# A change to a kernel

A Trainium2 kernel in raw Bass. Each change is traced through the code before it is run; then its result is given, and at the end why.

## The inputs

From the reference program:

~~~python
kernel_name = 'mk_perceiver_d2_seqx_r4_3369b1'
~~~

The reference program's inputs, by name, type and shape:

~~~text
x: float32 [2, 256, 256]
ctx_768: float32 [2, 4096, 192]
L0_xattn_Wq: float32 [256, 1024]
L0_xattn_Wk: float32 [192, 1024]
L0_xattn_Wv: float32 [192, 1024]
L0_xattn_Wo: float32 [1024, 256]
L0_xattn_bo: float32 [256]
L0_xattn_q_down: float32 [256, 32]
L0_xattn_q_up: float32 [32, 1024]
L0_xattn_q_alpha: float32 [1]
L0_xattn_k_down: float32 [192, 32]
L0_xattn_k_up: float32 [32, 1024]
L0_xattn_k_alpha: float32 [1]
L0_xattn_v_down: float32 [192, 32]
L0_xattn_v_up: float32 [32, 1024]
L0_xattn_v_alpha: float32 [1]
L0_xattn_o_down: float32 [1024, 32]
L0_xattn_o_up: float32 [32, 256]
L0_xattn_o_alpha: float32 [1]
L0_xattn_Wk_ipa: float32 [192, 1024]
L0_xattn_Wv_ipa: float32 [192, 1024]
L0_attn_W_in: float32 [1288, 256]
L0_attn_b_in: float32 [1288]
L0_attn_conv_w: float32 [768, 4]
L0_attn_conv_b: float32 [768]
L0_attn_dt_bias: float32 [8]
L0_attn_A_log: float32 [8]
L0_attn_D: float32 [8]
L0_attn_norm_w: float32 [512]
L0_attn_W_out: float32 [256, 512]
L0_attn_b_out: float32 [256]
L0_ffn_gate_w: float32 [8, 256]
L0_ffn_w_gate: float32 [8, 128, 256]
L0_ffn_w_up: float32 [8, 128, 256]
L0_ffn_w_down: float32 [8, 256, 128]
L1_xattn_Wq: float32 [256, 256]
L1_xattn_bq: float32 [256]
L1_xattn_Wk: float32 [192, 256]
L1_xattn_bk: float32 [256]
L1_xattn_Wv: float32 [192, 256]
L1_xattn_bv: float32 [256]
L1_xattn_Wo: float32 [256, 256]
L1_xattn_bo: float32 [256]
L1_xattn_ln_gamma: float32 [256]
L1_xattn_ln_beta: float32 [256]
L1_attn_w_q: float32 [256, 256]
L1_attn_w_k: float32 [256, 256]
L1_attn_w_v: float32 [256, 256]
L1_attn_w_o: float32 [256, 256]
L1_ffn_gate_w: float32 [8, 256]
L1_ffn_beta: float32 [8]
L1_ffn_gate_proj_w: float32 [8, 256, 512]
L1_ffn_up_proj_w: float32 [8, 256, 512]
L1_ffn_down_proj_w: float32 [8, 512, 256]
L1_ffn_shared_gate_w: float32 [1, 256, 512]
L1_ffn_shared_up_w: float32 [1, 256, 512]
L1_ffn_shared_down_w: float32 [1, 512, 256]
~~~

## The kernel

This version passes the check below. Parts that the changes do not touch are left out, as marked.

~~~python
from contextlib import ExitStack
import numpy as np
import concourse.bass as bass
from concourse import mybir
from concourse.alu_op_type import AluOpType as ALU
F32 = mybir.dt.float32
F32R = mybir.dt.float32r
U32 = mybir.dt.uint32
ACT = mybir.ActivationFunctionType
AX = mybir.AxisListType.X
P = 128
B = 2
L = 256
D = 256
T = B * L
TT = T // P
# ... lines 17 to 23 left out
class Core:
    def __init__(self, nc, ctx, args):
# ... lines 26 to 28 left out
        self.ident = self.sbuf(ctx, "ident", [P, P])
        self.ones = self.sbuf(ctx, "ones", [P, P])
        self.psum = ctx.enter_context(nc.psum_tensor("psum_banks", [P, 8, BANK], F32))
    def sbuf(self, ctx, name, shape, dtype=F32, side=None):
        return ctx.enter_context(self.nc.sbuf_tensor(self.unused(name), shape, dtype, side=side or "left"))
    def sem(self, ctx, name, lasting=False):
        semaphore = (self.program if lasting else ctx).enter_context(self.nc.semaphore(self.unused(name)))
        if not lasting:
            assert semaphore.num not in self.counted, "a semaphore that hasn't been cleared since its last use"
            self.counted.add(semaphore.num)
        return semaphore
    def clear_semaphores(self):
# ... lines 41 to 43 left out
        with self.nc.Block() as block:
            @block.gpsimd
            def _(pool):
                for first, last in zip(firsts, lasts):
# ... lines 48 to 54 left out
def setup(core, meanwhile):
    nc = core.nc
    with ExitStack() as ctx:
        x_in = core.sem(ctx, "x_in")
        zeroed = core.sem(ctx, "zeroed")
        with nc.Block() as block:
# ... lines 61 to 67 left out
            def _(pool):
                pool.memset(core.ident[:, :], 0.0).then_inc(zeroed, 1)
                pool.memset(core.ones[:, :], 1.0)
                pool.wait_ge(zeroed, 1)
                pool.affine_select(out=core.ident[:, :], in_=core.ident[:, :], compare_op=ALU.not_equal, fill=1.0,
                                   base=0, pattern=[[-1, P]], channel_multiplier=1)
def layernorm_transposed(core, xnT, tag, meanwhile=None):
    nc, psum = core.nc, core.psum
    with ExitStack() as ctx:
# ... lines 77 to 88 left out
        with nc.Block() as block:
# ... lines 90 to 116 left out
            def _(pe):
                for t in range(TT):
                    pe.wait_ge(xn_ready, t + 1)
                    for c in range(DC):
                        last = pe.transpose(psum[:, c, t * P:(t + 1) * P], xn[:, t, c * P:(c + 1) * P],
                                            core.ident[:, :])
# ... lines 123 to 159 left out
def l0_weights(core, w_parts, s, wk, wv, parts_stored):
    nc, psum = core.nc, core.psum
    wq, raw, up, down, alpha = s.wq, s.raw, s.up, s.down, s.alpha
    with ExitStack() as ctx:
# ... lines 164 to 173 left out
        with nc.Block() as block:
# ... lines 175 to 180 left out
            def _(pe):
                for semaphore, count in s.loads:
                    pe.wait_ge(semaphore, count)
                for i in range(6):
                    last = pe.transpose(psum[0:RANK, i // 4, i % 4 * P:(i % 4 + 1) * P], down[:, i, :], core.ident[:, :])
# ... lines 186 to 224 left out
def l0_queries(core, wq, xnT, qT, last, tokens):
    nc, psum = core.nc, core.psum
    with ExitStack() as ctx:
        q_done = core.sem(ctx, "q_done")
        q_kept = core.sem(ctx, "q_kept")
        with nc.Block() as block:
            @block.sync
            def _(sp):
                for dst, src in last.pairs:
                    sp.dma_start(dst, src).then_inc(last.arrived, 16)
                for step in range(tokens.SLOTS):
                    tokens.start(sp, step)
# ... lines 237 to 272 left out
def l0_last_weights_and_context(core, last, qT, p_ipaT, parts_stored, first_w, tokens, started, cA_hi, cA_lo, cB):
    nc, psum = core.nc, core.psum
    HK = H0 * IPA
    G, SLOTS, STEPS_C = tokens.G, tokens.SLOTS, tokens.STEPS
    tok, wA, wB = last.tok, last.wA, last.wB
    with ExitStack() as ctx:
# ... lines 279 to 284 left out
        top = core.sbuf(ctx, "s_ipa_max", [P, TT * H0])
# ... lines 286 to 303 left out
        with nc.Block() as block:
            @block.sync
            def _(sp):
# ... lines 307 to 310 left out
                for i in range(started, STEPS_C):
                    if i >= SLOTS:
                        sp.wait_ge(turned, i - SLOTS + 1)
                    tokens.start(sp, i)
# ... lines 315 to 318 left out
            def _(pe):
                def turn(i):
                    pe.wait_ge(tokens.arrived[i % SLOTS], 32 * (i // SLOTS + 1))
# ... lines 322 to 324 left out
                    turn_tokens(pe, core, 2 * (i % 2), tokens.tok[:, i % SLOTS, :, :]).then_inc(turned, 1)
                pe.wait_ge(last.arrived, 16 * len(last.pairs))
                pe.transpose(psum[:, 4, 0:B * IPA], tok[:, 0:P], core.ident[0:B * IPA, 0:B * IPA])
                pe.transpose(psum[0:CB, 4, B * IPA:2 * B * IPA], tok[:, P:CD],
                             core.ident[0:B * IPA, 0:B * IPA]).then_inc(tok_turned, 1)
                turn(0)
# ... lines 331 to 337 left out
                turn(1)
                pe.wait_ge(k_ready, 4)
                for b in range(B):
# ... lines 341 to 344 left out
                    turn(2 + b)
                for t in range(TT):
                    pe.wait_ge(sT_kept, t // 2 + 1)
                    done = pe.transpose(psum[:, 4, t * HK:(t + 1) * HK], sT[:, t * P:(t + 1) * P], core.ident[0:HK, 0:HK])
                done.then_inc(s_done, 1)
                for i in range(4, STEPS_C - 1):
                    turn(i)
                pe.wait_ge(soft, 5)
                for t in range(TT):
                    done = pe.transpose(psum[0:HK, 5, t * P:(t + 1) * P],
                                        e[:, t * H0:(t + 1) * H0, :].rearrange("p h k -> p (h k)"), core.ident[:, :])
                done.then_inc(p_turned, 1)
                turn(STEPS_C - 1)
            @block.vector
            def _(dve):
# ... lines 360 to 389 left out
                dve.tensor_reduce(top[:, :], sp, AX, ALU.max).then_inc(soft, 1)
                dve.wait_ge(soft, 1)
                dve.tensor_tensor(s[:, :, :], sp, top[:, :, None].to_broadcast([P, TT * H0, IPA]),
# ... lines 393 to 444 left out
def turn_tokens(pe, core, bank, tok):
    for g in range(4):
        for w in range(2):
            last = pe.transpose(core.psum[:, bank + w, g * P:(g + 1) * P], tok[:, g, w * P:(w + 1) * P], core.ident[:, :])
# ... lines 449 to 454 left out
        self.core, self.b = core, b
# ... lines 456 to 458 left out
        rows = slice(step * self.G * P, (step + 1) * self.G * P)
# ... lines 460 to 462 left out
FIRST_STEP = -1
LAST_STEP = UNITS * STEPS
# ... lines 465 to 478 left out
def steps_of_pieces():
    first, second, top, behind = ({g: [] for g in range(FIRST_STEP, LAST_STEP)} for _ in range(4))
    for m in range(1, UNITS):
        for c in range(CHUNKS):
            if (m, c) != (1, 0):
                second[key_step(m, c)].append(("keys", m, c))
            for i in range(2):
                top[max_step(m, c, i)].append(("max", m, c, i))
# ... lines 487 to 493 left out
    return first, second, top, behind
# ... lines 495 to 500 left out
def l0_attention(core, keep, late, first_w, cA_hi, cA_lo, cB, qT, p_ipaT):
# ... lines 502 to 507 left out
    first, second, top, behind = steps_of_pieces()
    in_bank0 = [("keys", 1, 0)] + [p for g in range(FIRST_STEP, LAST_STEP) for p in first[g] + second[g] + behind[g]]
    before_in_bank0 = dict(zip(in_bank0, [("keys", 0, CHUNKS - 2)] + in_bank0))
    wide = nc.dram_tensor("ctx_second_wide", (N, 2 * P), F32, kind="Internal").ap()
    with ExitStack() as ctx:
# ... lines 513 to 518 left out
        neg_max = core.sbuf(ctx, "neg_max", [P, 4])
# ... lines 520 to 525 left out
        sem = lambda n: core.sem(ctx, n)
# ... lines 527 to 570 left out
        with nc.Block() as block:
# ... lines 572 to 669 left out
            def _(dve):
# ... lines 671 to 705 left out
                def maxima(m):
                    dve.wait_ge(m_read, (m + 1) * CHUNKS * 2)
                    dve.tensor_reduce(neg_max[:, :], part_max[:, :, :, :].rearrange("p h t c -> p (h t) c"), AX,
# ... lines 709 to 768 left out
                for g in range(FIRST_STEP, LAST_STEP):
# ... lines 770 to 774 left out
                    for piece in top[g][:1] + second[g] + top[g][1:] if maximum_first(g) else second[g] + top[g]:
# ... lines 776 to 797 left out
            def _(pe):
# ... lines 799 to 806 left out
                def prepare(piece, alone=False):
# ... lines 808 to 849 left out
                    if kind in ("turn_a", "turn_b"):
                        c, part = piece[2], cA_lo if kind == "turn_a" else cB
                        pe.wait_ge(tok_in[c % 4], (c // 4 + 1) * 32)
                        for g in range(CHUNK // P):
                            tile = slice(c * CHUNK + g * P, c * CHUNK + (g + 1) * P)
                            last = pe.transpose(psum[:, bank, g * P:(g + 1) * P], part[:, tile].bitcast(F32), core.ident[:, :])
                        last.then_inc(turned, 1)
                def spread_maxima(m):
                    pe.wait_ge(max_ready, m + 1)
                    for i in range(2):
                        for h in range(2):
                            at = 2 * h + i
                            last = pe.matmul(psum[rows(h), 1, i * P:(i + 1) * P], neg_max[:, at:at + 1].to_broadcast([P, HD0]),
                                             core.ident[:, :], start=True, stop=True, tile_position=(0, HD0 * h))
# ... lines 864 to 918 left out
                def output_part(step):
                    ident = core.ident
                    if 1 <= step <= 8:
                        pe.wait_ge(o_kept, step)
                    if step in (0, 1):
                        if step == 0:
                            pe.wait_ge(wo_in, 16 * len(o.wo_pairs))
                        for i in range(4):
                            last = pe.transpose(psum[0:RANK, 0, i * P:(i + 1) * P], o.down[:, 4 * step + i, :], ident[:, :])
# ... lines 928 to 933 left out
                    if step == 6:
                        pe.wait_ge(ipa_in, 16 * len(o.ipa_pairs))
                        pe.transpose(psum[:, 0, 0:B * IPA], o.tok[:, 0:P], ident[0:B * IPA, 0:B * IPA])
                        pe.transpose(psum[0:CB, 0, B * IPA:2 * B * IPA], o.tok[:, P:CD],
                                     ident[0:B * IPA, 0:B * IPA]).then_inc(o_turned, 1)
# ... lines 939 to 972 left out
                for g in range(FIRST_STEP, LAST_STEP):
# ... lines 974 to 988 left out
                    for piece in top[g][:1]:
# ... lines 990 to 992 left out
                    for piece in top[g][1:]:
# ... lines 994 to 1002 left out
def l0_cross_attention(core, keep):
# ... lines 1004 to 1006 left out
    with ExitStack() as attention, ExitStack() as late:
# ... lines 1008 to 1011 left out
        with ExitStack() as early:
# ... lines 1013 to 1017 left out
            tokens = ContextLoads(core, early, 0)
# ... lines 1019 to 1022 left out
            l0_queries(core, w_qkv.wq, xnT, qT, last, tokens)
            l0_last_weights_and_context(core, last, qT, p_ipaT, parts_stored, first_w, tokens, tokens.SLOTS, cA_hi, cA_lo, cB)
# ... lines 1025 to 1034 left out
def turned_weights(core, items, tag, loads):
    nc, psum = core.nc, core.psum
    with ExitStack() as ctx:
        turned = core.sem(ctx, tag + "_w_turned")
        kept = [core.sem(ctx, f"{tag}_w_kept{i}") for i in range(2)]
        with nc.Block() as block:
            @block.tensor
            def _(pe):
                for semaphore, count in loads:
                    pe.wait_ge(semaphore, count)
                for i, (src, dst) in enumerate(items):
# ... lines 1046 to 1048 left out
                    pe.transpose(psum[0:cols, i % 8, 0:rows], src, core.ident[0:rows, 0:rows]).then_inc(turned, 1)
            @block.scalar
            def _(act):
                for i, (src, dst) in enumerate(items):
# ... lines 1053 to 1057 left out
            def _(dve):
                for i, (src, dst) in enumerate(items):
# ... lines 1060 to 1063 left out
def start_loads(core, ctx, pairs, tag):
# ... lines 1065 to 1078 left out
    return [(semaphore, 16 * len(lot)) for semaphore, lot in zip(arrived, lots)]
# ... lines 1080 to 1173 left out
def ssm_scan(core, s):
    nc, psum = core.nc, core.psum
    UNITS = B * SH
    with ExitStack() as ctx:
# ... lines 1178 to 1197 left out
        with nc.Block() as block:
# ... lines 1199 to 1213 left out
            def _(pe):
# ... lines 1215 to 1220 left out
                for t in range(TT):
                    if t >= 2:
                        pe.wait_ge(x_ready, t - 1)
                    for c in range(XT):
                        last = pe.transpose(psum[:, 2 + t % 2, c * P:(c + 1) * P], s.xbc[:, c, t * P:(t + 1) * P],
                                            core.ident[:, :])
# ... lines 1227 to 1387 left out
def l0_state_space(core, s):
    with ExitStack() as ctx:
# ... lines 1390 to 1398 left out
        items = [(s.w_in[:, t, c * P:(c + 1) * P], s.w_inT[:, c, t * P:(t + 1) * P])
                 for t in range(full) for c in range(DC)]
        items += [(s.w_in[0:SH, full, c * P:(c + 1) * P], s.w_inT[:, c, full * P:DPROJ]) for c in range(DC)]
        items += [(s.w_out[:, r, c * P:(c + 1) * P], s.w_outT[:, c, r * P:(r + 1) * P])
                  for r in range(DC) for c in range(XT)]
        turned_weights(core, items, "ssm", s.loads)
# ... lines 1405 to 1409 left out
def route(core, xnT, gate_w, beta, top, weight, tag):
    nc, psum = core.nc, core.psum
    with ExitStack() as ctx:
# ... lines 1413 to 1420 left out
        index_f = core.sbuf(ctx, tag + "_index_f", [P, TT, top])
        e = core.sbuf(ctx, tag + "_exp_logit", [P, TT, EX])
        sigmoid = core.sbuf(ctx, tag + "_sigmoid", [P, TT, EX])
        chosen = core.sbuf(ctx, tag + "_chosen", [P, top, TT, EX])
# ... lines 1425 to 1436 left out
        with nc.Block() as block:
# ... lines 1438 to 1447 left out
            def _(pe):
                pe.wait_ge(gate_in, loads)
                for c in range(DC):
                    last = pe.transpose(psum[:, 0, c * EX:(c + 1) * EX], gate[:, c * P:(c + 1) * P],
                                        core.ident[0:EX, 0:EX])
# ... lines 1453 to 1464 left out
            def _(dve):
# ... lines 1466 to 1488 left out
                dve.tensor_copy(index_f[:, :, :], index[:, :, 0:top]).then_inc(index_ready, 1)
# ... lines 1490 to 1494 left out
                for k in range(top):
                    for t in range(TT):
                        out = weight[:, t, :] if top == 1 else chosen[:, k, t, :]
                        dve.scalar_tensor_tensor(out, number[:, :], index_f[:, t, k:k + 1], sigmoid[:, t, :],
                                                 ALU.is_equal, ALU.mult).then_inc(picked, 1)
                if top == 2:
                    dve.wait_ge(picked, top * TT)
# ... lines 1502 to 1512 left out
def l0_mixture(core, s):
    nc, psum, a = core.nc, core.psum, core.args
    with ExitStack() as ctx:
# ... lines 1516 to 1519 left out
        items = []
        for e in range(EX):
            items += [(s.raw[:, k, e, c * P:(c + 1) * P], gate_upT[:, e, k, c, :]) for k in range(2) for c in range(DC)]
            items += [(s.raw_down[:, e, c, :], downT[:, e, c * P:(c + 1) * P]) for c in range(DC)]
        turned_weights(core, items, "moe0", s.loads)
        layernorm_transposed(core, xnT, "moe0")
        route(core, xnT, a["L0_ffn_gate_w"], None, 1, weight, "moe0")
        with ExitStack() as late:
# ... lines 1528 to 1540 left out
            with nc.Block() as block:
                @block.tensor
                def _(pe):
                    for t in range(TT):
                        last = pe.transpose(psum[0:EX, 0, t * P:(t + 1) * P], weight[:, t, :], core.ident[:, :])
                    last.then_inc(turned, 1)
                    pe.wait_ge(weightT_ready, 1)
                    def spread_weight(e):
                        if e >= 1:
                            pe.wait_ge(xs_ready, e)
                        pe.matmul(psum[:, 1, :], core.ident[0:EX, e:e + 1].to_broadcast([EX, P]), weightT[:, :],
# ... lines 1552 to 1614 left out
def fetch_expert(s, engine, slot, sources, at):
    for dst, src, k in zip((s.w_gu[:, slot, 0], s.w_gu[:, slot, 1], s.wd[:, slot]), sources, (DC, DC, MT)):
# ... lines 1617 to 1777 left out
H1, HD1 = 16, 16
GROUP = 4
GROUPS = H1 // GROUP
GD = GROUP * HD1
VW = HD1 + 1
HEAD_PAIRS = H1 // 2
SCALE1 = HD1 ** -0.5
NORM_EPS = 1e-12
def l1x_queries(core, s):
    nc, psum = core.nc, core.psum
    with ExitStack() as ctx:
# ... lines 1789 to 1795 left out
        q_hi = core.sbuf(ctx, "q1_normed_hi", [P, TT, H1, HD1], F32R)
        qn = core.sbuf(ctx, "q1_parts", [P, TT, H1, 4, HD1])
# ... lines 1798 to 1806 left out
        with nc.Block() as block:
            @block.tensor
            def _(pe):
# ... lines 1810 to 1814 left out
                for t in range(TT):
                    pe.wait_ge(qn_ready, 2 * t + 2)
                    for pair in range(HEAD_PAIRS):
                        last = pe.transpose(psum[:, pair, t * P:(t + 1) * P],
                                            qn[:, t, 2 * pair:2 * pair + 2, :, :].rearrange("p h a d -> p (h a d)"),
                                            core.ident[:, :])
# ... lines 1821 to 1825 left out
            def _(dve):
# ... lines 1827 to 1836 left out
                for t in range(TT):
                    dve.tensor_scalar(q_hi[:, t, :, :], s.Qp[:, t, :].rearrange("p (h d) -> p h d", d=HD1),
                                      norm[:, t:t + 1], None, ALU.mult).then_inc(q_hi_ready, 1)
                for t in range(TT):
                    dve.wait_ge(q_hi_ready, t + 1)
                    dve.tensor_copy(qn[:, t, :, 0:2, :],
                                    q_hi[:, t, :, None, :].bitcast(F32).to_broadcast([P, H1, 2, HD1])).then_inc(qn_ready, 1)
                    dve.scalar_tensor_tensor(qn[:, t, :, 2, :], s.Qp[:, t, :].rearrange("p (h d) -> p h d", d=HD1),
# ... lines 1845 to 1847 left out
                for pair in range(0, HEAD_PAIRS, 2):
                    dve.tensor_copy(s.q_parts[:, pair, :], psum[:, pair, :])
            @block.scalar
            def _(act):
# ... lines 1852 to 1857 left out
                for pair in range(1, HEAD_PAIRS, 2):
# ... lines 1859 to 1890 left out
def l1x_keys_values(core, b, s, keys, values, inv_norm, k_ready):
    nc, psum = core.nc, core.psum
    G = 4
    with ExitStack() as ctx:
# ... lines 1895 to 1900 left out
        sem = lambda n: core.sem(ctx, n)
# ... lines 1902 to 1916 left out
        with nc.Block() as block:
            @block.gpsimd
            def _(pool):
                pool.memset(values[:, :, :, :, HD1], 1.0)
# ... lines 1921 to 1942 left out
            def _(pe):
                passes = ((0, cA_hi), (1, cA_hi), (0, cA_lo), (2, cB), (3, cB))
                def turn(c, slot, i):
# ... lines 1946 to 1975 left out
                def chunk(c, slot, after, first=False):
                    project_keys(c, slot)
                    if after:
                        turn(c + 1, *after)
# ... lines 1980 to 1983 left out
                turn(0, 0, 0)
# ... lines 1985 to 1993 left out
            def _(act):
# ... lines 1995 to 2000 left out
                def keys_hi(c, d):
                    act.wait_ge(k_done, c * 2 + d + 1)
                    for half in range(2):
                        rows = slice(GD * half, GD * (half + 1))
# ... lines 2005 to 2026 left out
            def _(dve):
# ... lines 2028 to 2037 left out
                def keys_lo(c, d):
                    for half in range(2):
                        rows, other = slice(GD * half, GD * (half + 1)), slice(GD * (1 - half), GD * (2 - half))
# ... lines 2041 to 2045 left out
                def keep_values(c):
                    for half in range(2):
                        dve.wait_ge(v_done, c * 2 + half + 1)
                        for j in range(2):
                            last = dve.tensor_tensor(
                                values[:, :, bass.ds(c * G + 2 * half + j, 1), :, 0:HD1].rearrange("p g a h d -> p (g a) h d"),
                                psum[:, 4 + half, j * D:(j + 1) * D].rearrange("p (g h d) -> p g h d", h=GROUP, d=HD1),
                                s.bv[:, :].rearrange("p (g h d) -> p g h d", h=GROUP, d=HD1), ALU.add)
# ... lines 2054 to 2080 left out
def load_key_pairs(sp, s, keys, g, half, k_ready):
    cols = slice(half * HT * P, (half + 1) * HT * P)
    for r in range(GROUP):
        hi, lo = GD * (g % 2) + HD1 * r, GD * (1 - g % 2) + HD1 * r
        for i, row in enumerate((hi, lo, hi)):
            to = GD * (r % 2) + HD1 * i
            sp.dma_start(s.k_pairs[to:to + HD1, half, r // 2, :].bitcast(F32),
                         keys[row:row + HD1, g, cols].bitcast(F32)).then_inc(k_ready[half], 16)
def l1x_attention(core, b, s, keys, inv_norm, k_ready):
# ... lines 2090 to 2092 left out
    with ExitStack() as ctx:
        probs = core.sbuf(ctx, "probs1", [P, 4, GROUP, L])
        sem = lambda n: core.sem(ctx, n)
# ... lines 2096 to 2099 left out
        with nc.Block() as block:
# ... lines 2101 to 2121 left out
            def _(pe):
                def scores(step):
# ... lines 2124 to 2129 left out
                    for pair in range(2):
                        for h in range(2):
                            rows = slice(GD * h, GD * (h + 1))
# ... lines 2133 to 2153 left out
def l1x_output(core, s):
    nc, psum = core.nc, core.psum
    with ExitStack() as ctx:
        inv = core.sbuf(ctx, "o1_inv", [P, TT, H1])
# ... lines 2158 to 2165 left out
        sem = lambda n: core.sem(ctx, n)
# ... lines 2167 to 2169 left out
        with nc.Block() as block:
# ... lines 2171 to 2178 left out
            def _(pe):
                for t in range(TT):
                    for g in range(GROUPS):
                        last = pe.transpose(psum[:, t, g * P:(g + 1) * P], s.o_raw[:, g, t * P:(t + 1) * P], core.ident[:, :])
                    last.then_inc(turned, 1)
                for t in range(TT):
                    pe.wait_ge(o_ready, t + 1)
                    for c in range(DC):
                        last = pe.transpose(psum[:, 4 + c, t * P:(t + 1) * P], o[:, t, c * P:(c + 1) * P], core.ident[:, :])
# ... lines 2188 to 2194 left out
            def _(dve):
                for t in range(TT):
                    dve.wait_ge(turned, t + 1)
                    got = psum[:, t, :].rearrange("p (h w) -> p h w", w=32)
                    dve.reciprocal(inv[:, t, :], got[:, :, HD1]).then_inc(o_step, 1)
                    dve.wait_ge(o_step, t + 1)
                    dve.tensor_tensor(o[:, t, :].rearrange("p (h d) -> p h d", d=HD1), got[:, :, 0:HD1],
                                      inv[:, t, :, None].to_broadcast([P, H1, HD1]), ALU.mult).then_inc(o_ready, 1)
# ... lines 2203 to 2233 left out
def l1_cross_attention(core, ctx):
    s = Tiles()
    s.Qp = core.sbuf(ctx, "Qp", [P, TT, D])
    s.q_parts = core.sbuf(ctx, "q1_parts_turned", [P, HEAD_PAIRS, T], F32R)
# ... lines 2238 to 2264 left out
def fetch_l1_self_attention(core, ctx):
    a, s = core.args, Tiles()
    s.cos = core.sbuf(ctx, "rope_cos_t", [P, 2, HD1])
    s.sin = core.sbuf(ctx, "rope_sin_t", [P, 2, HD1])
# ... lines 2269 to 2275 left out
def l1_self_attention(core, s):
    nc, psum = core.nc, core.psum
    with ExitStack() as ctx:
# ... lines 2279 to 2282 left out
        items = []
        for i in range(4):
            for r in range(DC):
                for c in range(DC):
                    dst = woT[:, c, r * P:(r + 1) * P] if i == 3 else qkvT[:, c, i * D + r * P:i * D + (r + 1) * P]
                    items.append((s.raw[:, i, r, c * P:(c + 1) * P], dst))
        turned_weights(core, items, "self", s.loads)
        layernorm_transposed(core, xnT, "self")
        v_flat = core.sbuf(ctx, "v_self", [P, TT * H1 * VW + 16])
        v = v_flat[:, 0:TT * H1 * VW].rearrange("p (t h d) -> p t h d", t=TT, h=H1)
        turned_parts = core.sbuf(ctx, "qk_self_parts_turned", [P, 2, HEAD_PAIRS, T], F32R)
        with ExitStack() as mid:
            qk = core.sbuf(mid, "qk_rotated", [P, TT, 2 * D])
            qk_sin = core.sbuf(mid, "qk_sin", [P, TT, 2 * D])
            qk_hi = core.sbuf(mid, "qk_self_hi", [P, TT, 2 * H1, HD1], F32R)
            parts = core.sbuf(mid, "qk_self_parts", [P, TT, 2, H1, 4, HD1])
# ... lines 2299 to 2302 left out
            rounds = [(side, first) for first in (0, HEAD_PAIRS // 2) for side in range(2)]
            def turned_bank(r, i):
                return 4 * (1 - r % 2) + i
            def turned_to(r, i):
                side, first = rounds[r]
                return turned_parts[:, side, first + i, :]
            with nc.Block() as block:
                @block.gpsimd
                def _(pool):
                    pool.memset(parts[:, :, 0, :, 3, :], 0.0)
                    pool.memset(parts[:, :, 1, :, 3, 1:HD1], 0.0)
                    pool.memset(parts[:, :, 1, :, 3, 0:1], 1.0).then_inc(padded, 1)
                    pool.memset(v[:, :, :, HD1], 1.0)
                    pool.memset(v_flat[:, TT * H1 * VW:], 0.0)
# ... lines 2317 to 2320 left out
                def _(pe):
                    for t in range(TT):
                        if t >= 2:
                            pe.wait_ge(rotated, 3 * (t - 1))
                            pe.wait_ge(v_kept, t - 1)
                        for c in range(DC):
                            last = pe.matmul(psum[:, t % 2, :], xnT[:, c, t * P:(t + 1) * P], qkvT[:, c, 0:2 * D], start=c == 0, stop=c == DC - 1)
                        last.then_inc(qk_done, 1)
                        for c in range(DC):
                            last = pe.matmul(psum[:, 2 + t % 2, 0:D], xnT[:, c, t * P:(t + 1) * P], qkvT[:, c, 2 * D:3 * D], start=c == 0, stop=c == DC - 1)
                        last.then_inc(v_done, 1)
                    pe.wait_ge(padded, 1)
                    for r, (side, first) in enumerate(rounds):
                        if r == 1:
                            pe.wait_ge(rotated, 3 * TT)
                            pe.wait_ge(v_kept, TT)
                        if r >= 2:
                            pe.wait_ge(kept[0], 2 * (r - 1))
                            pe.wait_ge(kept[1], 2 * (r - 1))
                        for t in range(TT):
                            if r == 0:
                                pe.wait_ge(hi_spread, 2 * (t + 1))
                                pe.wait_ge(lo_ready, 2 * (t + 1))
                            for i in range(HEAD_PAIRS // 2):
                                last = pe.transpose(psum[:, turned_bank(r, i), t * P:(t + 1) * P],
                                                    parts[:, t, side, 2 * (first + i):2 * (first + i) + 2, :, :].rearrange("p h a d -> p (h a d)"),
                                                    core.ident[:, :])
                        last.then_inc(turned, 1)
                @block.scalar
                def _(act):
                    def spread_hi(t):
                        act.wait_ge(hi_ready, t + 1)
                        act.activation(parts[:, t, 0, :, 0:2, :], qk_hi[:, t, 0:H1, None, :].bitcast(F32).to_broadcast([P, H1, 2, HD1]),
                                       ACT.Copy).then_inc(hi_spread, 1)
                        k_slots = parts[:, t, 1, :, :, :].rearrange("p h (s two) d -> p h s two d", two=2)[:, :, :, 0, :]
                        act.activation(k_slots, qk_hi[:, t, H1:2 * H1, None, :].bitcast(F32).to_broadcast([P, H1, 2, HD1]),
                                       ACT.Copy).then_inc(hi_spread, 1)
                    for t in range(TT):
                        act.wait_ge(v_done, t + 1)
                        act.activation(v[:, t, :, 0:HD1], psum[:, 2 + t % 2, 0:D].rearrange("p (h d) -> p h d", d=HD1),
                                       ACT.Copy).then_inc(v_kept, 1)
                        if t >= 1:
                            spread_hi(t - 1)
                    spread_hi(TT - 1)
                    for r in range(len(rounds)):
                        act.wait_ge(turned, r + 1)
                        for i in range(2):
                            act.activation(turned_to(r, i), psum[:, turned_bank(r, i), :], ACT.Copy).then_inc(kept[0], 1)
                @block.vector
                def _(dve):
                    def rotate(t):
                        dve.wait_ge(qk_done, t + 1)
                        got = psum[:, t % 2, :].rearrange("p (h d) -> p h d", d=HD1)
                        pairs = psum[:, t % 2, :].rearrange("p (h d two) -> p h d two", d=HD1 // 2, two=2)
                        out = qk_sin[:, t, :].rearrange("p (h d two) -> p h d two", d=HD1 // 2, two=2)
                        signed = sin[:, t % 2, :].rearrange("p (d two) -> p d two", two=2)
                        dve.tensor_tensor(qk[:, t, :].rearrange("p (h d) -> p h d", d=HD1), got,
                                          cos[:, t % 2, None, :].to_broadcast([P, 2 * H1, HD1]), ALU.mult).then_inc(rotated, 1)
                        for part in range(2):
                            dve.tensor_tensor(out[:, :, :, part], pairs[:, :, :, 1 - part],
                                              signed[:, None, :, part].to_broadcast([P, 2 * H1, HD1 // 2]),
                                              ALU.mult).then_inc(rotated, 1)
                    def split(t):
                        whole = qk[:, t, :].rearrange("p (h d) -> p h d", d=HD1)
                        dve.wait_ge(summed, t + 1)
                        dve.tensor_copy(qk_hi[:, t, :, :], whole).then_inc(hi_ready, 1)
                        dve.wait_ge(hi_ready, t + 1)
                        for side, slot in ((0, 2), (1, 1)):
                            heads = slice(side * H1, (side + 1) * H1)
                            dve.tensor_tensor(parts[:, t, side, :, slot, :], whole[:, heads, :], qk_hi[:, t, heads, :].bitcast(F32),
                                              ALU.subtract).then_inc(lo_ready, 1)
                    for t in range(TT):
                        rotate(t)
                        if t >= 1:
                            split(t - 1)
                    split(TT - 1)
                    for r in range(len(rounds)):
                        dve.wait_ge(turned, r + 1)
                        for i in range(2, 4):
                            dve.tensor_copy(turned_to(r, i), psum[:, turned_bank(r, i), :]).then_inc(kept[1], 1)
# ... lines 2401 to 2413 stand in the diff
        o = core.sbuf(ctx, "self_o", [P, TT, D])
        oT = core.sbuf(ctx, "self_oT", [P, DC, T])
        sem = lambda n: core.sem(ctx, n)
# ... lines 2417 to 2423 stand in the diff
            return 2 + 2 * (i % SLOTS)
        with nc.Block() as block:
            @block.sync
            def _(sp):
# ... lines 2428 to 2438 stand in the diff
                    item, bank = items[i], bank_of(i)
                    if i >= SLOTS:
                        other = items[i - SLOTS]
                        pe.wait_ge(ready[other[0]], count[other])
                    if item[0] == "turn":
                        b = item[1]
# ... lines 2445 to 2456 stand in the diff
                            for h in range(2):
                                rows = slice(GD * h, GD * (h + 1))
                                last = pe.matmul(psum[:, bank + h, pair * L:(pair + 1) * L], turned_parts[rows, still, 2 * g + pair, tile],
                                                 turned_parts[rows, moving, 2 * g + pair, whole], start=True, stop=True)
                    last.then_inc(s_done, 1)
                def weigh(item):
                    _, b, g, k = item
                    n = count[item] - 1
                    group = b * GROUPS + g
                    pe.wait_ge(p_ready, n + 1)
                    if k == 0 and group >= 2:
                        pe.wait_ge(kept, group - 1)
                    for r in range(GROUP):
                        at = ((b * QT + k) * H1 + g * GROUP + r) * VW
                        last = pe.matmul(psum[32 * r:32 * r + 32, group % 2, 0:L], v_flat[:, at:at + 32],
                                         probs[:, n % 4, r % 2 * 2 + r // 2, :], start=k == 0, stop=k == QT - 1,
                                         tile_position=(0, 32 * r))
                    last.then_inc(pv_done, 1)
                scores(0)
                scores(1)
                for i, item in enumerate(items):
                    if i + 2 < len(items):
                        scores(i + 2)
                    if item[0] == "exp":
                        weigh(item)
                pe.wait_ge(kept, B * GROUPS)
                for t in range(TT):
                    for g in range(GROUPS):
                        last = pe.transpose(psum[:, t, g * P:(g + 1) * P], o_raw[:, g, t * P:(t + 1) * P], core.ident[:, :])
                    last.then_inc(back, 1)
                for t in range(TT):
                    pe.wait_ge(o_ready, t + 1)
                    for c in range(DC):
                        last = pe.transpose(psum[:, 6 + c, t * P:(t + 1) * P], o[:, t, c * P:(c + 1) * P], core.ident[:, :])
                last.then_inc(o_turned, 1)
                pe.wait_ge(oT_ready, DC)
                for t in range(TT):
                    for c in range(DC):
                        last = pe.matmul(psum[:, t, 0:D], oT[:, c, t * P:(t + 1) * P], woT[:, c, :], start=c == 0, stop=c == DC - 1)
                    last.then_inc(y_done, 1)
            @block.scalar
            def _(act):
                for i, item in enumerate(items):
                    bank = bank_of(i)
                    if item[0] == "exp":
                        n = count[item] - 1
                        act.wait_ge(s_done, i + 1)
                        if n >= 4:
                            act.wait_ge(pv_done, n - 3)
                        act.activation(probs[:, n % 4, :, :], psum[:, bank:bank + 2, :].rearrange("p t (a q) -> p (t a) q", q=L),
                                       ACT.Exp, scale=SCALE1).then_inc(p_ready, 1)
                    if item[0] == "turn":
                        b = item[1]
                        act.wait_ge(s_done, i + 1)
                        act.activation(neg_turned[:, b * L:(b + 1) * L], psum[0:H1, bank, 0:L], ACT.Copy).then_inc(neg_ready, 1)
            @block.vector
            def _(dve):
                def keep(item):
                    _, b, g, k = item
                    if k == QT - 1:
                        dve.wait_ge(pv_done, count[item])
                        dve.tensor_copy(o_raw[:, g, b * L:(b + 1) * L], psum[:, (b * GROUPS + g) % 2, 0:L]).then_inc(kept, 1)
                for i, item in enumerate(items):
                    bank = bank_of(i)
# ... lines 2521 to 2527 stand in the diff
                        keep(items[i - 3])
                for item in items[-3:]:
                    keep(item)
                for t in range(TT):
                    dve.wait_ge(back, t + 1)
                    got = psum[:, t, :].rearrange("p (h w) -> p h w", w=32)
                    dve.reciprocal(inv[:, t, :], got[:, :, HD1]).then_inc(inv_ready, 1)
                    dve.wait_ge(inv_ready, t + 1)
                    dve.tensor_tensor(o[:, t, :].rearrange("p (h d) -> p h d", d=HD1), got[:, :, 0:HD1],
                                      inv[:, t, :, None].to_broadcast([P, H1, HD1]), ALU.mult).then_inc(o_ready, 1)
                dve.wait_ge(o_turned, 1)
                for c in range(DC):
                    dve.tensor_copy(oT[:, c, :], psum[:, 6 + c, :]).then_inc(oT_ready, 1)
                for t in range(TT):
                    dve.wait_ge(y_done, t + 1)
                    dve.tensor_tensor(core.x[:, t, :], core.x[:, t, :], psum[:, t, 0:D], ALU.add)
def store(core, out):
    nc = core.nc
    with ExitStack() as ctx:
        stored = core.sem(ctx, "stored")
        with nc.Block() as block:
            @block.sync
            def _(sp):
                sp.dma_start(out.rearrange("b (t p) d -> p (b t) d", p=P), core.x[:, :, :]).then_inc(stored, 16)
                sp.wait_ge(stored, 16)
def perceiver(nc, args, out):
    with ExitStack() as ctx:
        core = Core(nc, ctx, args)
        with ExitStack() as layer:
            w_state_space, w_mixture = l0_cross_attention(core, layer)
            core.clear_semaphores()
            l0_state_space(core, w_state_space)
            core.clear_semaphores()
            l0_mixture(core, w_mixture)
            core.clear_semaphores()
        with ExitStack() as layer:
            w_self, w_mixture = l1_cross_attention(core, layer)
            core.clear_semaphores()
            l1_self_attention(core, w_self)
            core.clear_semaphores()
            l1_mixture(core, w_mixture)
        store(core, out)
def rope_tables():
    rates = np.power(10000.0, np.arange(8) / 8.0).astype(np.float32)
    angle = (np.arange(L, dtype=np.float32)[:, None] * rates[None, :]).astype(np.float64)
    cos, sin = np.cos(angle).astype(np.float32), np.sin(angle).astype(np.float32)
    return np.repeat(cos, 2, 1), np.stack([-sin, sin], -1).reshape(L, 16)
def kernel(**inputs):
    import concourse.bacc as bacc
    from concourse.bass_utils import run_bass_kernel_spmd
    nc = bacc.Bacc("TRN2", target_bir_lowering=False, num_devices=1)
    cos, sin = rope_tables()
    arrays, args = {}, {}
    for name, value in {**inputs, "rope_cos": cos, "rope_sin": sin}.items():
        value = np.ascontiguousarray(value)
        arrays["in_" + name] = value
        args[name] = nc.dram_tensor("in_" + name, value.shape, mybir.dt.from_np(value.dtype), kind="ExternalInput").ap()
    out = nc.dram_tensor("out", (B, L, D), F32, kind="ExternalOutput").ap()
    perceiver(nc, args, out)
    result = run_bass_kernel_spmd(nc, [arrays], core_ids=[0])
    return result.results[0]["out"]
~~~

## The check

Each version is built for the chip and then run in the instruction-level simulator with its race detector on. The run must end, and the outputs must be finite and agree with the reference within bounds. A version can fail by a data race, a semaphore race, a deadlock, NaN or inf, wrong values, a read of memory that it has not written, or a refusal by the build. The simulator fills memory that was never written with NaN and refuses most reads of bytes that still belong to an earlier tile. The race detector takes semaphore waits and drains, with what follows from them, as order. Queue order serves between TensorE's matmuls and transposes, except in the row-tile case below; on another engine it does not order a compute instruction's write after an earlier compute instruction's read, whatever the distance. It also counts as data races, when nothing orders them, two engines on one PSUM bank and 32-partition quadrant, reads included; two matmuls from different row tiles of one tiling mode into one bank and quadrant; and two Pool instructions in which different Q7 cores both read or both write the same 16 partitions, the cores being counted from each operand's start partition. A wait on an engine's compute instruction covers its earlier compute instructions. Most reads of SBUF or PSUM bytes last written under another tensor's name are refused, padding included.

## Change 1, to the kernel above

~~~diff
--- before.py
+++ after.py
@@ -2401,13 +2401,10 @@
         QT = L // P
         tops = [[("top", b, t, g) for t in range(QT) for g in range(GROUPS)] for b in range(B)]
         exps = [[("exp", b, g, k) for g in range(GROUPS) for k in range(QT)] for b in range(B)]
-        items = tops[0] + [("turn", 0)] + tops[1][:3]
-        for e, top in zip(exps[0], tops[1][3:]):
-            items += [e, top]
-        items += [("turn", 1)] + exps[0][len(tops[1]) - 3:] + exps[1]
+        items = tops[0] + [("turn", 0)] + tops[1] + [("turn", 1)] + exps[0] + exps[1]
         count = {item: sum(other[0] == item[0] for other in items[:i + 1]) for i, item in enumerate(items)}
         probs = core.sbuf(ctx, "self_probs", [P, 4, GROUP, L])
-        neg_max = core.sbuf(ctx, "self_neg_max", [P, TT, 2, HEAD_PAIRS])
+        neg_max = core.sbuf(ctx, "self_neg_max", [P, TT, HEAD_PAIRS, 2])
         neg_turned = core.sbuf(ctx, "self_neg_max_turned", [H1, T], F32R)
         o_raw = core.sbuf(ctx, "self_o_raw", [P, GROUPS, T])
         inv = core.sbuf(ctx, "self_inv", [P, TT, H1])
@@ -2417,7 +2414,7 @@
         s_done, max_ready, neg_ready, p_ready, pv_done, kept, inv_ready, o_ready, back, o_turned, oT_ready, y_done = (
             sem("self_" + n) for n in ("scores_done", "max_ready", "neg_ready", "probs_ready", "pv_done", "o_kept",
                                        "inv_ready", "o_ready", "o_back", "o_turned", "oT_ready", "y_done"))
-        neg_in = sem("self_neg_max_in")
+        neg_in = [sem(f"self_neg_max_in_b{b}") for b in range(B)]
         ready = {"top": max_ready, "turn": neg_ready, "exp": p_ready}
         SLOTS = 3
         def bank_of(i):
@@ -2428,11 +2425,9 @@
                 for b in range(B):
                     tokens = slice(b * L, (b + 1) * L)
                     sp.wait_ge(neg_ready, b + 1)
-                    for h in range(2):
-                        row = GD * h + 3 * HD1
-                        for j in range(HEAD_PAIRS):
-                            sp.dma_start(turned_parts[row:row + 1, 0, j, tokens].bitcast(F32),
-                                         neg_turned[h * HEAD_PAIRS + j:h * HEAD_PAIRS + j + 1, tokens].bitcast(F32)).then_inc(neg_in, 16)
+                    for j in range(HEAD_PAIRS):
+                        rows = turned_parts[3 * HD1:3 * HD1 + GD + 1:GD, 0, j, tokens]
+                        sp.dma_start(rows.bitcast(F32), neg_turned[2 * j:2 * j + 2, tokens].bitcast(F32)).then_inc(neg_in[b], 16)
             @block.tensor
             def _(pe):
                 def scores(i):
@@ -2445,12 +2440,12 @@
                         pe.wait_ge(max_ready, (b + 1) * len(tops[0]))
                         for t in range(QT):
                             last = pe.transpose(psum[0:H1, bank, t * P:(t + 1) * P],
-                                                neg_max[:, b * QT + t, :, :].rearrange("p h j -> p (h j)"), core.ident[:, :])
+                                                neg_max[:, b * QT + t, :, :].rearrange("p j h -> p (j h)"), core.ident[:, :])
                     else:
                         kind, b, x, y = item
                         g, at = (y, x) if kind == "top" else (x, y)
                         if kind == "exp":
-                            pe.wait_ge(neg_in, 16 * H1 * (b + 1))
+                            pe.wait_ge(neg_in[b], 16 * HEAD_PAIRS)
                         tile, whole = slice(b * L + at * P, b * L + (at + 1) * P), slice(b * L, (b + 1) * L)
                         still, moving = (0, 1) if kind == "top" else (1, 0)
                         for pair in range(2):
@@ -2521,7 +2516,7 @@
                     if item[0] == "top":
                         _, b, t, g = item
                         dve.wait_ge(s_done, i + 1)
-                        dve.tensor_reduce(neg_max[:, b * QT + t, :, 2 * g:2 * g + 2],
+                        dve.tensor_reduce(neg_max[:, b * QT + t, 2 * g:2 * g + 2, :].rearrange("p j h -> p h j"),
                                           psum[:, bank:bank + 2, :].rearrange("p h (a k) -> p h a k", k=L), AX, ALU.max,
                                           negate=True).then_inc(max_ready, 1)
                     if i >= 3 and items[i - 3][0] == "exp":
~~~

### Trace

1. The hunks in order.
- Hunk 1: `items` becomes `tops[0] + turn 0 + tops[1] + turn 1 + exps[0] + exps[1]`. This moves slots (`bank_of`, banks 2 to 7) and `count`. `neg_max` goes from [P, TT, 2, 8] to [P, TT, 8, 2].
- Hunk 2: `neg_in` becomes two semaphores, one per b.
- Hunk 3: the 16 one-row DMAs per b become 8 two-row DMAs from `neg_turned` into `turned_parts`, incrementing `neg_in[b]`.
- Hunk 4: the turn transpose reads "p j h -> p (j h)". The exp wait is `neg_in[b] >= 16 * HEAD_PAIRS`.
- Hunk 5: the reduce writes `neg_max[:, b * QT + t, 2 * g:2 * g + 2, :]` seen as p h j.

2. Indices of the list. QT = 2 and GROUPS = 4, so tops[b] and exps[b] have 8 entries each. tops[0] are i = 0..7, turn 0 is 8, tops[1] are 9..16, turn 1 is 17, exps[0] are 18..25, exps[1] are 26..33. That is 34 items, each once. The old list also held each item once, so nothing is lost. `count` gives max counts 1..16, turn 1 and 2, exp 1..16. The exps keep the order b, g, k, which `weigh` and `keep` need.

3. Does the PE stall for ever in the turns? `scores(8)` is issued at loop i = 6. It waits for items[5], `max_ready >= 6`, then `max_ready >= 8`. DVE supplies these from `s_done` 1..8, all issued earlier, and has no keep to do there, because items[i - 3] is a top. `scores(11)` waits for items[8], `neg_ready >= 1`; ACT gives it after `s_done >= 9`. `scores(17)` waits for `max_ready >= 14`, then 16; items 9..16 are already issued. These waits are all met.

4. The first exps. `scores(18)` waits for items[15], `max_ready >= 15`, and `neg_in[0] >= 128`. `scores(19)` waits for `max_ready >= 16`. `scores(20)` waits for items[17], `neg_ready >= 2`, which ACT gives at item 17, before any exp of its own. Then `weigh(18)` waits for `p_ready >= 1`, from ACT item 18, which needs `s_done >= 19`, already issued. A middle trip: `scores(22)` waits for `p_ready >= 2`; ACT item 22 (n = 4) waits for `pv_done >= 1`, from `weigh(18)`, issued earlier. Group 2 starts at item 22: `weigh(22)` waits for `kept >= 1`. DVE reaches `keep(items[19])` at i = 22 and needs `pv_done >= 2`, from `weigh(19)`. No top lies between these on DVE, so there is no cycle. The last: `weigh(33)` waits for `p_ready >= 16`, and `kept >= 6` was asked by item 32. The keep of items 31..33 follows the loop, while item 29 (n = 12, group 5) gives kept 6 at DVE i = 32. The chain closes.

5. PSUM reuse. Item i takes banks 2+2(i%3) and the next one. Turn 0 (i = 8) writes bank 6, partitions 0..15, after item 5 was reduced. Item 11 writes banks 6 and 7 after ACT copied turn 0; bank 7 was last read by DVE at item 5, covered by `max_ready >= 8`. Turn 1 (17) is in bank 6 after item 14, and item 20 comes after `neg_ready >= 2`. Its bank 7 was last read by item 14's reduce, covered by `max_ready >= 16`. Item 21, bank 2, waits for item 18's exp. The two row tiles, h = 0 and 1, write different banks, `bank + h`. A change between full-height transposes and half-height matmuls in one bank is separated by the same reader waits. Banks 0 and 1 alternate by group: group 2 needs kept 1, group 3 kept 2, which is the reader of its own bank.

6. The end of the section. After `kept >= 8` the PE transposes into banks 0..3. Item 33 uses banks 2 and 3 (33%3 = 0), and `weigh(33)` waited for its exp read. Banks 6 and 7 were last item 32's, covered by the same `p_ready`. No engine still holds them.

7. `probs` slots: n % 4, and ACT waits for `pv_done >= n - 3`. At n = 15, slot 3, it needs 12, which is the weigh of n = 11. This is the right slot.

8. The layout of the maxima. The reduce input is [P, h, a, k], so its result is [P, h, a]. The output view is [P, h, j] with steps 1 and 2, shape [P, 2, 2]: value (h, a) lands at `neg_max[.., 2g + a, h]`, flat 2(2g + a) + h. The output is fp32 in SBUF with dim 0 untouched, which is legal. Four groups fill all 16 words for each (b, t), and QT = 2 trips fill both rows of b before `max_ready` 8(b+1). The transpose reads 16 adjacent words and gives row 2j + h of psum[0:16]. No unwritten word is read.

9. The DMA rows. The slice 48:113:64 names partitions 48 and 112, the old `GD * h + 3 * HD1` for h = 0, 1. The source is rows 2j, 2j+1, that is h = 0, 1 of pair j. Both sides are [2, 256] fp32. The pair index j is `2 * g + pair` in the matmul, and h chooses the 64-row half, so each head gets its own negative maximum. Row 48 on the key side holds the 1.0 put in slot 3, element 0, so the exp score adds the right term.

10. Is a partition step of 64 legal? The Trainium skill's DMA page warns of non-leading dims that step partitions, and says the partition is taken from dim 0. Here the step stands in dim 0; the two index dims drop out and the last dim is contiguous. The rule that dim 0 steps exactly one row is given for compute engines' operands. The end, 113, is inside 128. No compute engine sees this pattern. What remains is whether the builder takes a stepped slice, which no printed line shows to be refused.

11. Can a DMA race with matmuls? For b = 0 it writes side 0, tokens 0:256, after `neg_ready >= 1`, which follows `max_ready >= 8` and so all reads of tops[0]. The concurrent tops[1] read side 0 and side 1 at tokens 256:512 only. For b = 1 it writes tokens 256:512 after all tops[1]; exps[0] read tokens 0:256. ACT's copy of turn 1 writes `neg_turned` columns 256:512, while b = 0 DMAs may still read 0:256. These bytes are disjoint, and the eight DMAs differ in j.

12. Semaphore counting. Now b = 1's DMAs may start while b = 0's are in flight, since turn 1 no longer follows exps[0]. With one shared semaphore, b = 1's increments could fill b = 0's wait. `neg_in[b]` separates them: eight DMAs of 16 give exactly 128, the wait value, so only full completion meets it. Both totals are awaited by the PE before the block ends, so a later clear finds nothing pending. `core.sem` is called once more; whether the count of numbers between clears has room is in left-out lines, and one more is small.

13. Other names: `neg_in` has its only uses in the two changed lines. `sem` is defined before the list comprehension. `max_ready`'s wait uses `len(tops[0])` = 8, still right. `neg_max` keeps its size.

14. Weighing. No failing step was found. The riskiest new access is the two-partition destination with step 64, closed by its place in dim 0. The riskiest order is the overlap of the two b's DMAs, closed by `pe.wait_ge(neg_in[b], 16 * HEAD_PAIRS)`. The forecast is a pass, with a small remainder for a refusal of the stepped slice.

Verdict before the run: it passes the check (chance of passing: 89 in 100).

### Result

The version passed the check. It also gave the right result on a Trainium2 chip.

## Why change 1 passed

A near version failed with a semaphore race:

~~~text
SemaphoreRace: SP (I-20451) increments semaphore 203:self_neg_max_in from 128 to 144 and is not ordered after PE (I-20548)'s wait for it >= 128, which can be met by SP (I-20442) (incremented it to 16), SP (I-20443) (incremented it to 32), SP (I-20444) (incremented it to 48), SP (I-20445) (incremented it to 64), SP (I-20446) (incremented it to 80), SP (I-20447) (incremented it to 96), SP (I-20448) (incremented it to 112), SP (I-20449) (incremented it to 128) and also by SP (I-20443) (incremented it to 32), SP (I-20444) (incremented it to 48), SP (I-20445) (incremented it to 64), SP (I-20446) (incremented it to 80), SP (I-20447) (incremented it to 96), SP (I-20448) (incremented it to 112), SP  [cut]
~~~

From that version to this one:

~~~diff
--- before.py
+++ after.py
@@ -2415,5 +2415,5 @@
             sem("self_" + n) for n in ("scores_done", "max_ready", "neg_ready", "probs_ready", "pv_done", "o_kept",
                                        "inv_ready", "o_ready", "o_back", "o_turned", "oT_ready", "y_done"))
-        neg_in = sem("self_neg_max_in")
+        neg_in = [sem(f"self_neg_max_in_b{b}") for b in range(B)]
         ready = {"top": max_ready, "turn": neg_ready, "exp": p_ready}
         SLOTS = 3
@@ -2428,5 +2428,5 @@
                     for j in range(HEAD_PAIRS):
                         rows = turned_parts[3 * HD1:3 * HD1 + GD + 1:GD, 0, j, tokens]
-                        sp.dma_start(rows.bitcast(F32), neg_turned[2 * j:2 * j + 2, tokens].bitcast(F32)).then_inc(neg_in, 16)
+                        sp.dma_start(rows.bitcast(F32), neg_turned[2 * j:2 * j + 2, tokens].bitcast(F32)).then_inc(neg_in[b], 16)
             @block.tensor
             def _(pe):
@@ -2446,5 +2446,5 @@
                         g, at = (y, x) if kind == "top" else (x, y)
                         if kind == "exp":
-                            pe.wait_ge(neg_in, 16 * HEAD_PAIRS * (b + 1))
+                            pe.wait_ge(neg_in[b], 16 * HEAD_PAIRS)
                         tile, whole = slice(b * L + at * P, b * L + (at + 1) * P), slice(b * L, (b + 1) * L)
                         still, moving = (0, 1) if kind == "top" else (1, 0)
~~~

The easiest place to break was the count on `neg_in`. In the new order `("turn", 1)` precedes every exp, so the PE issues its transpose before the first `neg_in` wait, at `scores(18)`. ACT's copy then gives `neg_ready` 2, and SP starts the DMAs of b = 1 with nothing ordering them after that wait or after the increments that it counts.

The near version used one semaphore, with the wait `16 * HEAD_PAIRS * (b + 1)`: 128 for b = 0. Its message shows this: SP's increment from 128 to 144 is the ninth DMA, the first of b = 1, and is unordered with PE's wait for >= 128, which other sets of increments can also meet. The DMA skill page describes the same hazard: two DMAs in flight on one semaphore can fill the count before the earlier one has landed.

The passing version gives each b its own `neg_in[b]`. Eight DMAs of 16 make exactly 128, so `pe.wait_ge(neg_in[b], 16 * HEAD_PAIRS)` needs all of them and no others.

The old kernel shared one semaphore safely: five exps of b = 0 stood before `("turn", 1)`, so the PE had passed the b = 0 wait before the turn that releases SP for b = 1.

The trace in hindsight. Step 12 decided it: b = 1's DMAs can overlap b = 0's, and "`neg_in[b]` separates them". Its remark that turn 1 "no longer follows exps[0]" fits only part of the old list, where five of the eight exps came first.

A false step, step 4: "item 29 (n = 12, group 5)". The count of item 29 is 12, so n = 11; the kept chain is unaffected.

Step 10 left open whether the builder takes the slice 48:113:64, and step 12 whether one more semaphore has room, which rested on left-out lines. The pass settles both, and the chip run also gave the right result.

To carry over. When work is reordered so that a second batch of DMAs can start before the wait on the first has passed, check whether both increment one semaphore; a cumulative wait such as 128 then 256 is safe only if something orders the second batch's increments after the first wait or after the increments that this wait counts.
